# A change to a kernel

A Trainium2 kernel in raw Bass. Each change is traced through the code before it is run; then its result is given, and at the end why.

## The inputs

From the reference program:

~~~python
kernel_name = 'mk_adj_ffn_d1_adj_r2_4bbfc5'
~~~

The reference program's inputs, by name, type and shape:

~~~text
x: float32 [10000, 128]
adj: float32 [10000, 10000]
L0_gnn_item_feat: float32 [10000, 128]
L0_gnn_W_item: float32 [128, 128]
L0_gnn_b_item: float32 [128]
L0_gnn_W_user: float32 [128, 128]
L0_gnn_b_user: float32 [128]
L0_ffn_gate_w: float32 [128, 8]
L0_ffn_gate_b: float32 [8]
L0_ffn_w1: float32 [8, 128, 512]
L0_ffn_b1: float32 [8, 512]
L0_ffn_w2: float32 [8, 512, 128]
L0_ffn_b2: float32 [8, 128]
~~~

## The kernel

This version passes the check below. Parts that the changes do not touch are left out, as marked.

~~~python
from contextlib import ExitStack
import concourse.bass as bass
from concourse import mybir
ALU = mybir.AluOpType
ACT = mybir.ActivationFunctionType
AX = mybir.AxisListType
F32 = mybir.dt.float32
F32R = mybir.dt.float32r
U32 = mybir.dt.uint32
HID = 128
USERS = 10000
ITEMS = 10000
TILES = 4
TP = 125
BLOCK = TILES * TP
BLOCKS = USERS // BLOCK
FULL = ITEMS // 128
REM = ITEMS - FULL * 128
# ... lines 19 to 29 left out
EARLY = 2
assert sum(SIZES) == CHUNKS and GMAX <= 4 and BLOCKS * BLOCK == USERS
EXPERTS = 8
FF = 512
FC = FF // 128
CAP = -(-5 * USERS // (4 * EXPERTS))
SLOT_P = 98
UNIT = 4 * SLOT_P
UNITS_E = -(-CAP // UNIT)
SLOTS_E = UNITS_E * UNIT
SLOTS = EXPERTS * SLOTS_E
# ... lines 41 to 46 left out
LAG_IN, LAG_MID, LAG_Y, LAG_OUT = 1, 2, 3, 4
YRING = 4
REC = 132
C_GATE, C_RSTD, C_NB, C_TOK = 128, 129, 130, 131
# ... lines 51 to 57 left out
W2 = FC * HID + FC + 1
COLS = {}
_at = 0
for _name, _n in (("ident", 128), ("tri", TP), ("rev", TILES * EXPERTS), ("tok", 2 * TILES),
                  ("w_user", HID), ("gate_w", EXPERTS), ("gate_b", TILES * EXPERTS),
                  ("run_at", 1), ("run_no", EXPERTS), ("edge_of", EXPERTS),
                  ("starts", RUNS), ("edge_no", 1), ("edge_at", 1), ("b_user", 1),
                  ("expert_no", EXPERTS), ("unit_end", BODY)):
# ... lines 66 to 72 stand in the diff
            return ctx.enter_context(nc.sbuf_tensor(name, shape, dt))
        def sem(name):
            return ctx.enter_context(nc.semaphore(name))
        cst = sb("cst", [128, NCONST])
        def const(name, rows=128):
            a, b = COLS[name]
            return cst[0:rows, a:b]
        ident = const("ident")
# ... lines 81 to 83 left out
        h_raw = nc.alloc_sbuf_tensor_at("h_raw", [128, CHUNKS * HID], F32, offset=h_at)
        raw_at = nc.sbuf_base
        raw = sb("raw", [128, RAW, GMAX * BLOCK])
# ... lines 87 to 93 stand in the diff
        w_item, b_item = gnn[:, 0:HID], gnn[:, HID:2 * HID]
        late = sb("late", [128, 2 * TILES * REC])
        rec = late[0:TP, :].rearrange("p (q j c) -> p q j c", q=2, j=TILES)
# ... lines 97 to 100 left out
        st = sb("st", [TP, TILES, 6])
        mv = sb("mv", [TP, TILES, 2])
        ve = sb("ve", [TP, TILES])
        xst = sb("xst", [TP, TILES, 6])
        xmv = sb("xmv", [TP, TILES, 2])
        xve = sb("xve", [TP, TILES])
# ... lines 107 to 110 left out
        lg = sb("lg", [TP, TILES, EXPERTS])
# ... lines 112 to 157 left out
        def in_h_lo(at, n):
            return h_lo[:, at:at + 2 * n].rearrange("p (r n) -> p r n", r=2)
        SORT_AT = 16 * HID
# ... lines 161 to 167 left out
        order = sb("order", [1, EXPERTS], U32)
        landed_at = sb("landed_at", [1, BODY], U32)
# ... lines 170 to 176 stand in the diff
        ps_mid = [bank[0], bank[2], bank[3], bank[1]]
        ps_in, ps_y, ps_out = bank[4], bank[5], bank[6]
# ... lines 179 to 185 left out
        scattered = [sem(f"scattered{i}") for i in range(2)]
        passed_on = [sem(f"passed_on{i}") for i in range(2)]
# ... lines 188 to 200 left out
        x_var = sem("x_var")
        x_rstd = sem("x_rstd")
        x_norm = sem("x_norm")
        xl_ready = sem("xl_ready")
# ... lines 205 to 219 stand in the diff
        run_ready = sem("run_ready")
        count_done = sem("count_done")
        slots_ready = sem("slots_ready")
        dve_chain = sem("dve_chain")
# ... lines 224 to 246 left out
        class Chain:
            def __init__(self, eng, s, per):
                self.eng, self.s, self.per, self.n, self.base = eng, s, per, 0, 0
            def round(self, r):
                assert self.n in (0, self.per), (self.n, self.per)
                self.n, self.base = 0, r * self.per
            def did(self, ins):
                ins.then_inc(self.s, 1)
                self.n += 1
            def link(self, ins):
                self.did(ins)
                self.eng.wait_ge(self.s, self.base + self.n)
# ... lines 259 to 275 left out
        def has(at, lag, first=EARLY):
            return at is None or first <= at - lag < UNITS
        def is_last(b, of=1):
            return isinstance(b, int) and b >= BLOCKS - of
# ... lines 280 to 294 left out
        def _(sp):
            def load_items(g):
# ... lines 297 to 300 left out
                sp.dma_start(items[:, g % 2, 0:b - a], items_t[:, a:b]).then_inc(items_loaded[g % 2], 16)
            def body(i, q):
                b = i * 2 + q
                fixed = isinstance(b, int)
                for g in range(GROUPS):
# ... lines 306 to 315 left out
                    if last:
                        rem_b = adj_r[b] if fixed else adj_r[bass.ds(b, 1), :, :].rearrange("o p n -> (o p) n")
                        sp.dma_start(raw[0:PACK, g % RAW, n:n + BLOCK], rem_b).then_inc(raw_loaded[g % RAW], 16)
# ... lines 319 to 325 left out
            sp.dma_start(cst[:, :], consts).then_inc(consts_loaded, 16)
            sp.dma_start(gnn[:, 0:2 * HID], item_consts).then_inc(consts_loaded, 16)
# ... lines 328 to 342 left out
            def load_rec(n):
                at = expert[n // UNITS_E] * (SLOTS_E // 4) + n % UNITS_E * SLOT_P
# ... lines 345 to 347 left out
                if n < EARLY:
                    sp.wait_ge(scattered[0], ALL_OF_17)
                    sp.wait_ge(scattered[1], ALL_OF_17 - TILES * 16)
                elif n < BODY:
                    for q in range(2):
                        sp.wait_ge(scattered[q], enough[n])
                elif n == BODY:
                    for q in range(2):
                        sp.wait_ge(scattered[q], ALL_LANDED)
                sp.dma_start(recq[:, n % BODY, :, :].rearrange("p j c -> p (j c)"),
                             rec_units[bass.ds(at, SLOT_P), :]).then_inc(recq_loaded[n % BODY], 16)
            def store_last_x1():
                sp.wait_ge(x1_ready, BLOCKS)
                sp.dma_start(out[(BLOCKS - 1) * BLOCK:USERS, :].rearrange("(p j) d -> p j d", j=TILES),
                             rec[:, 1, :, 0:HID]).then_inc(stored, 16)
# ... lines 363 to 373 left out
            sp.wait_ge(passed_on[0], BLOCKS // 2 * TILES * 16)
            sp.wait_ge(passed_on[1], (BLOCKS // 2 - 1) * TILES * 16)
# ... lines 376 to 379 left out
        def _(act):
            x_rows = x.rearrange("(r j) d -> r (j d)", j=TILES)
            parts = ((0, 112), (112, TP))
# ... lines 383 to 390 stand in the diff
                m = n - HID if g == GROUPS - 1 else n
                last = nc.scalar.copy(h_hi[:, a:a + m], h_raw[:, a:a + m])
                if m < n:
                    last = nc.scalar.copy(h_hi[0:REM, a + m:a + n], h_raw[0:REM, a + m:a + n])
                last.then_inc(h_hi_ready, 1)
            def high(b, g):
                act.wait_ge(raw_loaded[g % RAW], loads(b, g))
                if not isinstance(b, int) or b > 0 or g >= HI_RING:
                    act.wait_ge(hi_used, b * GROUPS + g - HI_RING + 1)
                    act.wait_ge(lo_ready, b * GROUPS + g - HI_RING + 1)
                if g == HI_RING - 1 and (not isinstance(b, int) or b > 0):
                    act.wait_ge(lo_used, b * GROUPS)
                m, n = full_cols(g), group_cols(g)
                last = nc.scalar.copy(a_hi[:, g % HI_RING, 0:m], raw[:, g % RAW, 0:m])
                if m < n:
                    last = nc.scalar.copy(a_hi[0:PACK, g % HI_RING, m:n], raw[0:PACK, g % RAW, m:n])
                last.then_inc(hi_ready, 1)
# ... lines 408 to 442 stand in the diff
            def body(i, q):
                b = i * 2 + q
                fixed = isinstance(b, int)
                for g in range(GROUPS):
                    high(b, g)
                    if fixed and b == 0 and g + 1 < GROUPS:
# ... lines 449 to 479 stand in the diff
            blocks(act, body)
            def bias_of(k, col):
                return wb2[:, k // UNITS_E % 2, FC * HID + col:FC * HID + col + 1]
            def split_w1(i, k):
                e = i * 2 + k // UNITS_E
                act.wait_ge(weights_loaded[k // UNITS_E], (i + 1) * 32)
                if not isinstance(i, int):
                    act.wait_ge(mid_done, (e - 1) * (UNITS_E * FC))
                nc.scalar.copy(w1_hi[:, k // UNITS_E, :], wb1[:, k // UNITS_E, :]).then_inc(w1_hi_ready, 1)
            def normalize_slots(i, k):
                n = i * BODY + k
                act.wait_ge(recq_loaded[k], (i + 1) * 16)
                if not isinstance(i, int) or n >= 2:
                    act.wait_ge(x2q_turned, n - 1)
                for j in range(4):
                    last = nc.scalar.activation(x2q[:, k % 2, j, :], recq[:, k, j, 0:HID], ACT.Identity,
                                                scale=recq[:, k, j, C_RSTD:C_RSTD + 1],
                                                bias=recq[:, k, j, C_NB:C_NB + 1])
                last.then_inc(x2q_ready, 1)
            def slots_high(i, k):
                n = i * BODY + k
                act.wait_ge(x2q_turned, n + 1)
                if not isinstance(i, int) or n >= 2:
                    act.wait_ge(mid_done, (n - 1) * FC)
                nc.scalar.copy(x2q_hi[:, k % 2, :], ps_in[:, 0:UNIT]).then_inc(x2q_hi_ready, 1)
            def take_mid(i, k):
# ... lines 506 to 508 left out
                for f in range(FC):
                    act.wait_ge(mid_done, n * FC + f + 1)
                    nc.scalar.activation(hm[:, k % 2, f, :], ps_mid[f][:, 0:UNIT], ACT.Relu,
                                         bias=bias_of(k, f)).then_inc(hm_ready, 1)
            def take_y(i, k):
                n = i * BODY + k
                act.wait_ge(y_done, n + 1)
                if not isinstance(i, int) or n >= 2:
                    act.wait_ge(y_turned, n - 1)
                nc.scalar.activation(yT[:, k % 2, :], ps_y[:, 0:UNIT], ACT.Identity,
                                     bias=bias_of(k, FC)).then_inc(yT_ready, 1)
            split_w1(0, 0)
            normalize_slots(0, 0)
            normalize_slots(0, 1)
            slots_high(0, 0)
# ... lines 524 to 541 stand in the diff
                if has(at, LAG_Y):
                    take_y(i, k - LAG_Y)
            steps(act, step)
# ... lines 545 to 551 stand in the diff
            rev = const("rev", TP).rearrange("p (j e) -> p j e", j=TILES)
            gate_b = const("gate_b", TP).rearrange("p (j e) -> p j e", j=TILES)
            def each(t):
                return t[:, :].unsqueeze(2).broadcast_to([TP, TILES, EXPERTS])
            def h_bias(g):
# ... lines 557 to 559 left out
                last = v.tensor_tensor(h_raw[:, a:a + m * HID].rearrange("p (c d) -> p c d", d=HID),
                                       ps_h[g % 2][:, 0:m * HID].rearrange("p (c d) -> p c d", d=HID),
                                       b_item.unsqueeze(1).broadcast_to([128, m, HID]), ALU.add)
# ... lines 563 to 584 left out
            def variance(rows_of, stats, means, out_var, own_chain, done):
                for j in range(TILES):
                    last = v.bn_stats(stats[:, j, :], rows_of[:, j, 0:HID])
                own_chain.did(last)
                wait_on_dve(dve, own_chain.s, own_chain.base + own_chain.n)
                for j in range(TILES):
                    last = v.bn_aggr(means[:, j, :], stats[:, j, :])
                own_chain.link(last)
                v.tensor_scalar(out_var[:, :].unsqueeze(2), means[:, :, 1:2], EPS, None,
                                ALU.add).then_inc(done, 1)
            def x_variance(i, q):
# ... lines 596 to 602 stand in the diff
                    dve.wait_ge(xl_ready, b)
# ... lines 604 to 618 stand in the diff
                variance(rec[:, q, :, :], st, mv, ve, x1_chain, var_ready)
            def x1_offset(n, q):
                dve.wait_ge(rstd_ready, n + 1)
# ... lines 622 to 631 stand in the diff
            def pick(n):
                dve.wait_ge(shifted, n + 1)
                chain.link(v.scalar_tensor_tensor(out=wmask[:, :, :], in0=lgm[:, :, :], scalar=0.0, in1=rev,
                                                  op0=ALU.is_ge, op1=ALU.mult))
                chain.link(v.tensor_reduce(best[:, :], wmask[:, :, :], AX.X, ALU.max))
                chain.link(v.tensor_tensor(oh[:, :, :], rev, each(best), ALU.is_equal))
                chain.did(v.tensor_copy(run[:, 0, :], oh[:, 0, :]))
                chain.link(v.tensor_tensor(run[:, 1, :], oh[:, 0, :], oh[:, 1, :], ALU.add))
                chain.link(v.tensor_tensor(run[:, 2, :], run[:, 1, :], oh[:, 2, :], ALU.add))
                v.tensor_tensor(run[:, 3, :], run[:, 2, :], oh[:, 3, :], ALU.add).then_inc(run_ready, 1)
            def find_unused():
# ... lines 643 to 649 left out
                v.tensor_tensor(clear_runs[:, :], used[:, :], const("run_no", RUNS),
                                ALU.add).then_inc(clear_runs_ready, 1)
            def find_edges():
                dve.wait_ge(hi_used, (BLOCKS - 1) * GROUPS + 4)
                unused_chain.link(v.tensor_scalar(begun[:, :], const("starts", EDGE), edge[:, :], None, ALU.is_lt))
                unused_chain.link(v.tensor_reduce(runs_begun[:, :], begun[:, :], AX.X, ALU.add))
                unused_chain.did(v.tensor_scalar(edge_no[:, :], runs_begun[:, :], float(RUN), const("edge_no", EDGE),
                                                 ALU.mult, ALU.add))
                unused_chain.link(v.tensor_scalar(edge_slot[:, :], runs_begun[:, :], float(RUN),
                                                  const("edge_at", EDGE), ALU.mult, ALU.add))
                unused_chain.link(v.tensor_tensor(taken[:, :], edge[:, :], edge_no[:, :], ALU.is_gt))
                v.scalar_tensor_tensor(out=clear_edge[:, :], in0=taken[:, :], scalar=BEYOND,
                                       in1=edge_slot[:, :], op0=ALU.mult, op1=ALU.add).then_inc(clear_edge_ready, 1)
            def find_order():
                order_chain = Chain(dve, dve_order_chain, 10)
                at = [SORT_AT]
                def scratch(n):
                    at[0] += n
                    return h_raw[0:1, at[0] - n:at[0]]
                def by_expert(t):
                    return t.unsqueeze(1).broadcast_to([1, EXPERTS, EXPERTS])
                def by_place(t):
                    return t.unsqueeze(2).broadcast_to([1, EXPERTS, EXPERTS])
                key, rank, placed_e, kept = (scratch(EXPERTS) for _ in range(4))
                more, here, of_e, of_n = (scratch(EXPERTS * EXPERTS).rearrange("p (a b) -> p a b", a=EXPERTS)
                                          for _ in range(4))
                late_unit = scratch(BODY).rearrange("p (a b) -> p a b", a=2)
                number = const("expert_no", 1)
                dve.wait_ge(hi_used, (BLOCKS - 1) * GROUPS + 5)
                order_chain.round(0)
                order_chain.link(v.scalar_tensor_tensor(out=key, in0=cut[0:1, :], scalar=float(2 * EXPERTS),
                                                        in1=rev[0:1, 0, :], op0=ALU.mult, op1=ALU.add))
                order_chain.link(v.tensor_tensor(more, by_expert(key), by_place(key), ALU.is_gt))
                order_chain.link(v.tensor_reduce(rank, more, AX.X, ALU.add))
                order_chain.link(v.tensor_tensor(here, by_expert(rank), by_place(number), ALU.is_equal))
                order_chain.did(v.tensor_tensor(of_e, here, by_expert(number), ALU.mult))
                order_chain.link(v.tensor_tensor(of_n, here, by_expert(cut[0:1, :]), ALU.mult))
                order_chain.did(v.tensor_reduce(placed_e, of_e, AX.X, ALU.add))
                order_chain.link(v.tensor_reduce(kept, of_n, AX.X, ALU.add))
                order_chain.did(v.tensor_scalar(order[:, :], placed_e, 0.0, None, ALU.add))
                order_chain.link(v.tensor_tensor(late_unit,
                                                 const("unit_end", 1).rearrange("p (a b) -> p a b", a=2),
                                                 kept[:, 0:2].unsqueeze(2).broadcast_to([1, 2, UNITS_E]), ALU.is_gt))
                v.tensor_scalar(landed_at[:, :], late_unit.rearrange("p a b -> p (a b)"), float(TILES * 16),
                                float(ALL_OF_17), ALU.mult, ALU.add).then_inc(order_ready, 1)
# ... lines 695 to 701 left out
            def settle(n, q):
# ... lines 703 to 714 left out
                chain.did(v.scalar_tensor_tensor(out=kept_out[:, q, :], in0=drop[:, :], scalar=-BEYOND,
                                                 in1=tok[:, 1, :], op0=ALU.mult, op1=ALU.add))
                v.scalar_tensor_tensor(out=slot[:, q, :], in0=drop[:, :], scalar=BEYOND,
                                       in1=slotf[:, :], op0=ALU.mult, op1=ALU.add).then_inc(slots_ready, 1)
            def body(i, q):
                b = i * 2 + q
                fixed = isinstance(b, int)
                for g in range(GROUPS):
# ... lines 723 to 725 left out
                    if fixed and b == 0 and g + 2 < GROUPS:
                        h_bias(g + 2)
# ... lines 728 to 761 stand in the diff
                    if g == 13 and (not fixed or 0 < b < BLOCKS - 1):
                        x1_offset(b - 1, 1 - q)
                    if g == 17 and (not fixed or b < BLOCKS - 1):
                        x_variance(i + q, 1 - q)
                    if g == 19 and fixed and b == 0:
                        dve.wait_ge(h_product, GROUPS)
                        v.memset(rec[:, :, :, :], 0.0)
            v.memset(ones[:, :], 1.0).then_inc(set_up, 1)
            v.memset(counts[:, :], 0.0).then_inc(set_up, 1)
# ... lines 771 to 776 stand in the diff
            h_bias(1)
            x_variance(0, 0)
            blocks(dve, body)
            def split_w1(i, k):
                e = k // UNITS_E
                dve.wait_ge(w1_hi_ready, i * 2 + e + 1)
                v.tensor_tensor(w1_lo[:, e, :], wb1[:, e, :], w1_hi[:, e, :].bitcast(F32),
                                ALU.subtract).then_inc(w1_lo_ready, 1)
            def slots_low(i, k):
                dve.wait_ge(x2q_hi_ready, i * BODY + k + 1)
                v.tensor_tensor(x2q_lo[:, k % 2, :], ps_in[:, 0:UNIT], x2q_hi[:, k % 2, :].bitcast(F32),
                                ALU.subtract).then_inc(x2q_lo_ready, 1)
            def gate_and_add(i, k):
# ... lines 790 to 795 left out
                v.tensor_tensor(yf.rearrange("p (j d) -> p j d", j=4),
                                ps_out[0:SLOT_P, :].rearrange("p (j d) -> p j d", j=4),
                                recq[:, r, :, C_GATE:C_GATE + 1].broadcast_to([SLOT_P, 4, HID]),
                                ALU.mult).then_inc(y_gated, 1)
# ... lines 800 to 802 left out
                v.tensor_scalar(ymask[:, 0, :].bitcast(U32), yf, 0.0, 0.0, ALU.mult,
                                ALU.not_equal).then_inc(y_parts, 1)
                dve.wait_ge(y_parts, n * 3 + 1)
                v.tensor_tensor(ypos[:, 0, :], ypos[:, 0, :], yneg[:, 0, :], ALU.add).then_inc(y_parts, 1)
# ... lines 807 to 811 left out
                v.tensor_tensor(yout[:, u, :, :], yf.rearrange("p (j d) -> p j d", j=4), recq[:, r, :, 0:HID],
                                ALU.add).then_inc(yout_ready, 1)
# ... lines 814 to 823 stand in the diff
            def step(i, k, at):
                if has(at, 0) and k % UNITS_E == 0:
                    split_w1(i, k)
                if has(at, LAG_IN):
                    slots_low(i, k - LAG_IN)
                if has(at, LAG_OUT, 0):
# ... lines 830 to 832 left out
        def _(pool):
            p = nc.gpsimd
            def x_scale(b):
                pool.wait_ge(x_var, b + 1)
                if not isinstance(b, int) or b > 0:
                    pool.wait_ge(xl_ready, b)
                p.tensor_tensor(xrs[:, :], xve[:, :], neghalf[:, :], ALU.pow).then_inc(x_rstd, 1)
            def x1_scale(n, q):
                pool.wait_ge(var_ready, n + 1)
                p.tensor_tensor(rec[:, q, :, C_RSTD:C_RSTD + 1], ve[:, :].unsqueeze(2),
                                neghalf[:, :].unsqueeze(2), ALU.pow).then_inc(rstd_ready, 1)
            def scatter(m, q):
                wait_on_pool(pool, slots_ready, m + 1, q)
                for j in range(TILES):
                    p.indirect_dma_start(rec_d, bass.IndirectOffsetOnAxis(ap=slot[:, q, j:j + 1], axis=0),
                                         rec[:, q, j, :], None, bounds_check=SLOTS - 1,
                                         oob_is_err=False).then_inc(scattered[q], 16)
            def pass_on(q):
                for j in range(TILES):
                    p.indirect_dma_start(out, bass.IndirectOffsetOnAxis(ap=kept_out[:, q, j:j + 1], axis=0),
                                         rec[:, q, j, 0:HID], None, bounds_check=USERS - 1,
                                         oob_is_err=False).then_inc(passed_on[q], 16)
# ... lines 855 to 905 left out
        def _(pe):
# ... lines 907 to 916 left out
            def high_part(b, q, g):
# ... lines 918 to 921 left out
                elif g == 0 and (not fixed or b > 1):
                    pe.wait_ge(gnn_ready, b - 1)
# ... lines 924 to 932 left out
            def low_part(b, q, g):
                pe.wait_ge(lo_ready, b * GROUPS + g + 1)
                for c in range(min(SIZES[g], FULL - FIRST[g])):
                    k = FIRST[g] + c
                    last = nc.tensor.matmul(acc[q][:, 0:BLOCK], h_hi[:, k * HID:(k + 1) * HID],
                                            a_lo[:, g % RAW, c * BLOCK:(c + 1) * BLOCK],
                                            start=False, stop=False)
                if g == GROUPS - 1:
                    if isinstance(b, int) and b == 0:
                        pe.wait_ge(h_packed, 32)
                    c = FULL - FIRST[g]
                    last = nc.tensor.matmul(acc[q][:, 0:BLOCK], h_hi[0:PACK, FULL * HID:CHUNKS * HID],
                                            a_hi[0:PACK, g % HI_RING, c * BLOCK:(c + 1) * BLOCK],
                                            start=False, stop=True)
# ... lines 947 to 954 stand in the diff
            def users(b, q):
# ... lines 956 to 983 stand in the diff
                nc.tensor.matmul(ps_count, ones[:, :], counts[:, :], start=False, stop=True).then_inc(count_done, 1)
            def total(m):
# ... lines 986 to 988 left out
            def body(i, q):
                b = i * 2 + q
                fixed = isinstance(b, int)
                for g in range(GROUPS):
# ... lines 993 to 998 left out
                        low_part(b - 1, 1 - q, GROUPS - 1)
                    if g == 4 and (not fixed or b > 1):
# ... lines 1001 to 1026 stand in the diff
            def turn_slots(i, k):
                n = i * BODY + k
                pe.wait_ge(x2q_ready, n + 1)
                if not isinstance(i, int) or n > 0:
                    pe.wait_ge(x2q_lo_ready, n)
                for j in range(4):
                    last = nc.tensor.transpose(ps_in[:, j * SLOT_P:(j + 1) * SLOT_P], x2q[:, k % 2, j, :],
                                               ident[0:SLOT_P, 0:SLOT_P])
                last.then_inc(x2q_turned, 1)
            def mid(i, k, chunks=range(FC)):
                n, w = i * BODY + k, k // UNITS_E % 2
                pe.wait_ge(w1_lo_ready, i * 2 + k // UNITS_E + 1)
                pe.wait_ge(x2q_lo_ready, n + 1)
                for f in chunks:
                    if not isinstance(i, int) or n > 0:
                        pe.wait_ge(hm_ready, (n - 1) * FC + f + 1)
                    cols = slice(f * 128, (f + 1) * 128)
                    to = ps_mid[f][:, 0:UNIT]
                    nc.tensor.matmul(to, w1_hi[:, w, cols], x2q_hi[:, k % 2, :], start=True, stop=False)
                    nc.tensor.matmul(to, w1_lo[:, w, cols], x2q_hi[:, k % 2, :], start=False, stop=False)
                    nc.tensor.matmul(to, w1_hi[:, w, cols], x2q_lo[:, k % 2, :], start=False,
                                     stop=True).then_inc(mid_done, 1)
            def second(i, k, chunks=range(FC)):
                n, w = i * BODY + k, k // UNITS_E % 2
                pe.wait_ge(hm_ready, (n + 1) * FC)
                if not isinstance(i, int) or n > 0:
                    pe.wait_ge(yT_ready, n)
                for f in chunks:
                    last = nc.tensor.matmul(ps_y[:, 0:UNIT], wb2[:, w, f * HID:(f + 1) * HID], hm[:, k % 2, f, :],
                                            start=(f == 0), stop=(f == FC - 1))
                    if f == FC - 1:
                        last.then_inc(y_done, 1)
            def turn_y(i, k):
                n = i * BODY + k
                pe.wait_ge(yT_ready, n + 1)
                if not isinstance(i, int) or n > 0:
                    pe.wait_ge(y_gated, n)
                for j in range(4):
                    last = nc.tensor.transpose(ps_out[0:SLOT_P, j * HID:(j + 1) * HID],
                                               yT[:, k % 2, j * SLOT_P:(j + 1) * SLOT_P], ident)
# ... lines 1067 to 1088 stand in the diff
                if has(at, LAG_OUT, 0):
                    turn_y(i, k - LAG_OUT)
                if has(at, LAG_Y):
                    second(i, k - LAG_Y)
            steps(pe, step)
def kernel(x, adj, L0_gnn_item_feat, L0_gnn_W_item, L0_gnn_b_item, L0_gnn_W_user, L0_gnn_b_user,
           L0_ffn_gate_w, L0_ffn_gate_b, L0_ffn_w1, L0_ffn_b1, L0_ffn_w2, L0_ffn_b2):
    import numpy as np
    import concourse.bacc as bacc
    from concourse.bass_utils import run_bass_kernel_spmd
    adj_t = np.asarray(adj).reshape(BLOCKS, TP, TILES, ITEMS).transpose(0, 3, 2, 1)
    adj_m = np.ascontiguousarray(
        adj_t[:, :FULL * 128].reshape(BLOCKS, FULL, 128, TILES, TP).transpose(0, 2, 1, 3, 4)
    ).reshape(BLOCKS, 128, FULL * BLOCK)
    adj_r = np.tile(adj_t[:, FULL * 128:].reshape(BLOCKS, REM, BLOCK), (1, 3, 1))
    consts = np.zeros((128, NCONST), np.float32)
    def put(name, a):
        lo, hi = COLS[name]
# ... lines 1107 to 1115 left out
    put("gate_b", np.tile(np.asarray(L0_ffn_gate_b), (TP, TILES)))
    e = np.arange(EXPERTS)
    put("run_at", (np.arange(RUNS) * RUN).astype(np.float32)[:, None])
    put("run_no", (e[None, :] * (SLOTS_E // RUN) + np.arange(RUNS)[:, None]).astype(np.float32))
    r = np.arange(EDGE)
    put("edge_of", (r[:, None] // RUN == e[None, :]).astype(np.float32))
    put("starts", np.tile((np.arange(RUNS) * RUN).astype(np.float32), (EDGE, 1)))
    put("edge_no", (r % RUN - RUN).astype(np.float32)[:, None])
    put("edge_at", (r // RUN * SLOTS_E + r % RUN - RUN).astype(np.float32)[:, None])
    put("expert_no", e[None, :].astype(np.float32))
    unit_end = np.minimum((np.arange(UNITS_E) + 1) * UNIT, CAP)
    put("unit_end", np.tile(unit_end, BODY // UNITS_E)[None, :].astype(np.float32))
    put("b_user", np.asarray(L0_gnn_b_user).reshape(HID, 1))
    arrays = {
        "adj_m": adj_m,
# ... lines 1131 to 1136 stand in the diff
        "w1": np.ascontiguousarray(np.asarray(L0_ffn_w1)),
        "w2": np.concatenate([
            np.asarray(L0_ffn_w2).reshape(EXPERTS, FC, 128, HID).transpose(0, 2, 1, 3).reshape(EXPERTS, 128, FC * HID),
            np.asarray(L0_ffn_b1).reshape(EXPERTS, FC, 128).transpose(0, 2, 1),
            np.asarray(L0_ffn_b2).reshape(EXPERTS, HID, 1)], axis=2),
# ... lines 1142 to 1145 left out
    rec_d = nc.dram_tensor("records", (SLOTS, REC), F32, kind="Internal").ap()
# ... lines 1147 to 1150 left out
~~~

## The check

Each version is built for the chip and then run in the instruction-level simulator with its race detector on. The run must end, and the outputs must be finite and agree with the reference within bounds. A version can fail by a data race, a semaphore race, a deadlock, NaN or inf, wrong values, a read of memory that it has not written, or a refusal by the build. The simulator fills memory that was never written with NaN and refuses most reads of bytes that still belong to an earlier tile.

## Change 1, to the kernel above

~~~diff
--- before.py
+++ after.py
@@ -66,7 +66,7 @@
     COLS[_name] = (_at, _at + _n)
     _at += _n
 NCONST = _at
-def build(nc, adj_m, adj_r, items_t, x, consts, item_consts, w1, w2, rec_d, out):
+def build(nc, adj_m, adj_r, items_t, x, x_t, consts, item_consts, w1, w2, rec_d, out):
     ctx = ExitStack()
     with ctx:
         def sb(name, shape, dt=F32):
@@ -87,7 +87,8 @@
         a_lo = nc.alloc_sbuf_tensor_at("a_lo", [128, RAW, GMAX * BLOCK], F32R, offset=raw_at)
         a_hi = sb("a_hi", [128, HI_RING, GMAX * BLOCK], F32R)
         zeros = h_raw[:, 0:RUN * REC]
-        xb = sb("xb", [TP, 2, TILES, HID])
+        xb = sb("xb", [TP, TILES, HID])
+        xT = sb("xT", [128, BLOCK])
         rows = sb("rows", [TP, TILES, HID])
         colsT = sb("colsT", [128, BLOCK])
         gnn = sb("gnn", [128, BLOCK])
@@ -170,7 +171,8 @@
         bank = [ctx.enter_context(nc.psum_tensor(f"bank{i}", [128, 512], F32)) for i in range(8)]
         acc = bank[0:2]
         ps_gnn, ps_x, _, ps_h0, ps_h1 = bank[2:7]
-        ps_logit = bank[7][0:TP, 2 * EXPERTS:(2 + TILES) * EXPERTS].rearrange("p (j e) -> p j e", j=TILES)
+        ps_logit, ps_logit_last = (t[0:TP, 2 * EXPERTS:(2 + TILES) * EXPERTS].rearrange("p (j e) -> p j e", j=TILES)
+                                   for t in (bank[4], bank[7]))
         ps_count = bank[7][0:TP, 0:EXPERTS]
         ps_total = bank[7][0:TP, EXPERTS:2 * EXPERTS]
         ps_h = [ps_h0, ps_h1]
@@ -205,15 +207,17 @@
         xl_turned = sem("xl_turned")
         xlT_ready = sem("xlT_ready")
         users_done = sem("users_done")
+        xT_loaded = sem("xT_loaded")
+        gate_mean_set = sem("gate_mean_set")
+        gate_mean_done = sem("gate_mean_done")
+        gate_centred = sem("gate_centred")
         gnn_ready = sem("gnn_ready")
-        gnn_turned = sem("gnn_turned")
+        x1T_ready = sem("x1T_ready")
+        x1_turned = sem("x1_turned")
         x1_ready = sem("x1_ready")
         var_ready = sem("var_ready")
         rstd_ready = sem("rstd_ready")
         norm_ready = sem("norm_ready")
-        x2_ready = sem("x2_ready")
-        x2_turned = sem("x2_turned")
-        x2T_ready = sem("x2T_ready")
         logits_done = sem("logits_done")
         shifted = sem("shifted")
         exp_done = sem("exp_done")
@@ -383,8 +387,10 @@
             def load_x(i, q):
                 b = i * 2 + q
                 for lo, hi in parts:
-                    act.dma_start(xb[lo:hi, q, :, :].rearrange("p j d -> p (j d)"),
+                    act.dma_start(xb[lo:hi, :, :].rearrange("p j d -> p (j d)"),
                                   x_rows[bass.ds(b * TP + lo, hi - lo), :]).then_inc(x_loaded[q], 16)
+            def load_xT(b):
+                act.dma_start(xT[:, :], x_t[bass.ds(b, 1), :, :].rearrange("o p n -> (o p) n")).then_inc(xT_loaded, 16)
             def h_high(g):
                 act.wait_ge(h_biased, g + 1)
                 a, n = FIRST[g] * HID, SIZES[g] * HID
@@ -408,35 +414,31 @@
             def take_gnn(n, q):
                 act.wait_ge(lo_used, (n + 1) * GROUPS)
                 if not isinstance(n, int) or n > 0:
-                    act.wait_ge(gnn_turned, n)
-                nc.scalar.activation(gnn[:, 0:BLOCK], acc[q][:, 0:BLOCK], ACT.Identity,
+                    act.wait_ge(logits_done, n)
+                    act.wait_ge(x1_turned, n)
+                nc.scalar.activation(gnn[:, 0:BLOCK], acc[q][:, 0:BLOCK], ACT.Relu,
                                      bias=const("b_user")).then_inc(gnn_ready, 1)
-            def normalize_x(b, q):
+            def take_x1(n, q, pairs):
+                act.wait_ge(x1_turned, n + 1)
+                if not isinstance(n, int) or n > 1:
+                    act.wait_ge(scattered[q], pairs * (TILES * 16))
+                    act.wait_ge(passed_on[q], pairs * (TILES * 16))
+                turned = ps_out if is_last(n) else ps_gnn
+                nc.scalar.copy(rec[:, q, :, 0:HID],
+                               turned[0:TP, :].rearrange("p (j d) -> p j d", j=TILES)).then_inc(x1_ready, 1)
+            def normalize_x(b):
                 act.wait_ge(x_norm, b + 1)
-                if not isinstance(b, int) or b > 1:
-                    act.wait_ge(x2_turned, b if is_last(b) else b - 1)
+                if not isinstance(b, int) or b > 0:
+                    act.wait_ge(xl_turned, b)
                 for j in range(TILES):
-                    last = nc.scalar.activation(rows[:, j, :], xb[:, q, j, :], ACT.Identity,
+                    last = nc.scalar.activation(rows[:, j, :], xb[:, j, :], ACT.Identity,
                                                 scale=xrs[:, j:j + 1], bias=xnb[:, j:j + 1])
                 last.then_inc(xl_ready, 1)
             def take_xl(b):
                 act.wait_ge(xl_turned, b + 1)
-                if not isinstance(b, int) or b > 1:
-                    act.wait_ge(logits_done, b if is_last(b) else b - 1)
+                if not isinstance(b, int) or b > 0:
+                    act.wait_ge(users_done, b)
                 nc.scalar.copy(colsT[:, :], ps_x[:, 0:BLOCK]).then_inc(xlT_ready, 1)
-            def normalize_x1(n, q):
-                act.wait_ge(norm_ready, n + 1)
-                act.wait_ge(xl_turned, n + 1 if is_last(n, 2) else n + 2)
-                for j in range(TILES):
-                    last = nc.scalar.activation(rows[:, j, :], rec[:, q, j, 0:HID], ACT.Identity,
-                                                scale=rec[:, q, j, C_RSTD:C_RSTD + 1],
-                                                bias=rec[:, q, j, C_NB:C_NB + 1])
-                last.then_inc(x2_ready, 1)
-            def take_x2(n):
-                act.wait_ge(x2_turned, n + 1)
-                act.wait_ge(users_done, n + 1 if is_last(n, 2) else n + 2)
-                turned = ps_out if is_last(n) else ps_x
-                nc.scalar.copy(colsT[:, :], turned[:, 0:BLOCK]).then_inc(x2T_ready, 1)
             def exps(m):
                 act.wait_ge(shifted, m + 1)
                 nc.scalar.activation(ex[:, :, :], lgm[:, :, :], ACT.Exp).then_inc(exp_done, 1)
@@ -449,31 +451,25 @@
                         h_high(g + 1)
                     if g == 4 and (not fixed or b > 0):
                         take_gnn(b - 1, 1 - q)
-                    if g == 6 and not is_last(b):
-                        normalize_x(b, q)
+                    if g == 6:
+                        normalize_x(b)
                     if g == 7 and (not fixed or b > 1):
                         exps(b - 2)
-                    if g == 11 and not is_last(b):
+                    if g == 8 and not is_last(b):
+                        act.wait_ge(xl_ready, b + 1)
+                        load_x(i + q, 1 - q)
+                    if g == 6 and is_last(b):
+                        take_x1(b - 1, 0, i + q - 1)
+                    if g == 10 and (not fixed or 0 < b < BLOCKS - 1):
+                        take_x1(b - 1, 1 - q, i + q - 1)
+                    if g == 11 and is_last(b):
+                        exps(b - 1)
+                    if g == 11:
                         take_xl(b)
-                    if fixed and b == 0 and g == 12:
-                        load_x(0, 1)
-                    if g == 13 and (not fixed or 0 < b < BLOCKS - 1):
-                        act.wait_ge(x1_ready, b)
-                        load_x(i + q, 1 - q)
-                    if g == 15 and (not fixed or 0 < b < BLOCKS - 1):
-                        normalize_x1(b - 1, 1 - q)
-                    if g == 19 and (not fixed or 0 < b < BLOCKS - 1):
-                        take_x2(b - 1)
-                    if is_last(b):
-                        if g == 10:
-                            normalize_x1(b - 1, 0)
-                        if g == 12:
-                            take_x2(b - 1)
-                            normalize_x(b, 1)
-                        if g == 14:
-                            take_xl(b)
-                        if g == 16:
-                            exps(b - 1)
+                    if g == 13:
+                        if not fixed or b > 0:
+                            act.wait_ge(x1T_ready, b)
+                        load_xT(b)
             load_x(0, 0)
             act.wait_ge(consts_loaded, 32)
             h_high(0)
@@ -524,18 +520,18 @@
             slots_high(0, 1)
             take_gnn(BLOCKS - 1, 1)
             take_mid(0, 0)
+            take_x1(BLOCKS - 1, 1, BLOCKS // 2 - 1)
             take_mid(0, 1)
-            normalize_x1(BLOCKS - 1, 1)
             take_y(0, 0)
-            take_x2(BLOCKS - 1)
             exps(BLOCKS - 1)
+            normalize_slots(0, 2)
             take_y(0, 1)
             def step(i, k, at):
                 if has(at, 0) and k % UNITS_E == 0:
                     split_w1(i, k)
                 if has(at, LAG_IN):
                     slots_high(i, k - LAG_IN)
-                if has(at, 0):
+                if has(at, 0, EARLY + 1):
                     normalize_slots(i, k)
                 if has(at, LAG_MID):
                     take_mid(i, k - LAG_MID)
@@ -545,7 +541,7 @@
         @block.vector
         def _(dve):
             v = nc.vector
-            chain = Chain(dve, dve_chain, 21)
+            chain = Chain(dve, dve_chain, 22)
             x_chain = Chain(dve, x_chain_done, 2)
             x1_chain = Chain(dve, x1_chain_done, 2)
             unused_chain = Chain(dve, dve_unused_chain, 9)
@@ -596,7 +592,7 @@
                 b = i * 2 + q
                 x_chain.round(b)
                 dve.wait_ge(x_loaded[q], (i + 1) * 32)
-                variance(xb[:, q, :, :], xst, xmv, xve, x_chain, x_var)
+                variance(xb[:, :, :], xst, xmv, xve, x_chain, x_var)
             def x_offset(b):
                 dve.wait_ge(x_rstd, b + 1)
                 if not isinstance(b, int) or b > 0:
@@ -604,15 +600,10 @@
                 v.scalar_tensor_tensor(out=xnb[:, :].unsqueeze(2), in0=xmv[:, :, 0:1], scalar=-1.0,
                                        in1=xrs[:, :].unsqueeze(2), op0=ALU.mult,
                                        op1=ALU.mult).then_inc(x_norm, 1)
-            def add_x(n, q, pairs):
-                dve.wait_ge(gnn_turned, n + 1)
-                if not isinstance(n, int) or n > 1:
-                    dve.wait_ge(scattered[q], pairs * (TILES * 16))
-                    dve.wait_ge(passed_on[q], pairs * (TILES * 16))
-                v.scalar_tensor_tensor(out=rec[:, q, :, 0:HID],
-                                       in0=(ps_out if is_last(n) else ps_gnn)[0:TP, :].rearrange("p (j d) -> p j d", j=TILES),
-                                       scalar=0.0,
-                                       in1=xb[:, q, :, :], op0=ALU.max, op1=ALU.add).then_inc(x1_ready, 1)
+            def add_x(n):
+                dve.wait_ge(gnn_ready, n + 1)
+                dve.wait_ge(xT_loaded, (n + 1) * 16)
+                v.tensor_tensor(gnn[:, :], gnn[:, :], xT[:, :], ALU.add).then_inc(x1T_ready, 1)
             def x1_variance(n, q):
                 x1_chain.round(n)
                 dve.wait_ge(x1_ready, n + 1)
@@ -622,10 +613,14 @@
                 v.scalar_tensor_tensor(out=rec[:, q, :, C_NB:C_NB + 1], in0=mv[:, :, 0:1], scalar=-1.0,
                                        in1=rec[:, q, :, C_RSTD:C_RSTD + 1], op0=ALU.mult,
                                        op1=ALU.mult).then_inc(norm_ready, 1)
-            def choose(n):
+            def choose(n, q):
                 chain.round(n)
                 dve.wait_ge(logits_done, n + 1)
-                chain.link(v.tensor_tensor(lg[:, :, :], ps_logit, gate_b, ALU.add))
+                dve.wait_ge(rstd_ready, n + 1)
+                raw_logit = ps_logit_last if is_last(n) else ps_logit
+                chain.link(v.tensor_tensor(lg[:, :, :], raw_logit, rec[:, q, :, C_RSTD:C_RSTD + 1].broadcast_to(
+                    [TP, TILES, EXPERTS]), ALU.mult))
+                chain.link(v.tensor_tensor(lg[:, :, :], lg[:, :, :], gate_b, ALU.add))
                 chain.did(v.tensor_scalar(tok[:, :, :], tok[:, :, :], float(BLOCK), None, ALU.add))
                 chain.link(v.tensor_reduce(mx[:, :], lg[:, :, :], AX.X, ALU.max))
                 v.tensor_tensor(lgm[:, :, :], lg[:, :, :], each(mx), ALU.subtract).then_inc(shifted, 1)
@@ -728,34 +723,32 @@
                     if g == 1:
                         x_offset(b)
                     if g == 2 and (not fixed or b > 1):
-                        choose(b - 2)
+                        choose(b - 2, q)
                     if g == 3 and (not fixed or b > 1):
                         pick(b - 2)
                     if is_last(b):
-                        if g == 5:
-                            add_x(b - 1, 0, i + q - 1)
+                        if g == 4:
+                            add_x(b - 1)
                         if g == 6:
                             x1_variance(b - 1, 0)
-                        if g == 8:
+                            find_edges()
+                        if g == 9:
                             x1_offset(b - 1, 0)
-                        if g == 9:
-                            find_edges()
+                            choose(b - 1, 0)
                         if g == 10:
-                            find_order()
-                        if g == 13:
-                            choose(b - 1)
-                        if g == 14:
                             pick(b - 1)
-                        if g == 16:
+                        if g == 12:
                             assign(b - 1, 0)
                             settle(b - 1, 0)
+                        if g == 14:
+                            find_order()
                     if g == 7 and (not fixed or b > 1):
                         assign(b - 2, q)
                     if g == 8 and (not fixed or b > 1):
                         settle(b - 2, q)
+                    if g == 5 and (not fixed or 0 < b < BLOCKS - 1):
+                        add_x(b - 1)
                     if g == 10 and (not fixed or 0 < b < BLOCKS - 1):
-                        add_x(b - 1, 1 - q, i + q - 1)
-                    if g == 11 and (not fixed or 0 < b < BLOCKS - 1):
                         x1_variance(b - 1, 1 - q)
                     if g == 12 and fixed and b == BLOCKS - 2:
                         find_unused()
@@ -771,6 +764,9 @@
             v.memset(neghalf[:, :], -0.5).then_inc(set_up, 1)
             dve.wait_ge(consts_loaded, 32)
             v.tensor_copy(tok[:, :, :].rearrange("p a j -> p (a j)"), const("tok", TP)).then_inc(set_up, 1)
+            v.memset(colsT[:, 0:HID], 1.0 / HID).then_inc(gate_mean_set, 1)
+            dve.wait_ge(gate_mean_done, 1)
+            v.tensor_tensor(const("gate_w"), const("gate_w"), ps_x[:, 0:EXPERTS], ALU.subtract).then_inc(gate_centred, 1)
             dve.wait_ge(set_up, 4)
             h_bias(0)
             h_low(0)
@@ -814,10 +810,10 @@
             split_w1(0, 0)
             slots_low(0, 0)
             slots_low(0, 1)
-            add_x(BLOCKS - 1, 1, BLOCKS // 2 - 1)
+            add_x(BLOCKS - 1)
             x1_variance(BLOCKS - 1, 1)
             x1_offset(BLOCKS - 1, 1)
-            choose(BLOCKS - 1)
+            choose(BLOCKS - 1, 1)
             pick(BLOCKS - 1)
             assign(BLOCKS - 1, 1)
             settle(BLOCKS - 1, 1)
@@ -947,8 +943,8 @@
                 last.then_inc(lo_used, 1)
             def turn_x(b):
                 pe.wait_ge(xl_ready, b + 1)
-                if not isinstance(b, int) or b > 1:
-                    pe.wait_ge(x2T_ready, b if is_last(b) else b - 1)
+                if not isinstance(b, int) or b > 0:
+                    pe.wait_ge(xlT_ready, b)
                 for j in range(TILES):
                     last = nc.tensor.transpose(ps_x[:, j * TP:(j + 1) * TP], rows[:, j, :], ident[0:TP, 0:TP])
                 last.then_inc(xl_turned, 1)
@@ -956,28 +952,23 @@
                 pe.wait_ge(xlT_ready, b + 1)
                 nc.tensor.matmul(acc[q][:, 0:BLOCK], const("w_user"), colsT[:, :], start=False,
                                  stop=False).then_inc(users_done, 1)
-            def turn_gnn(n):
-                pe.wait_ge(gnn_ready, n + 1)
+            def logits(n):
+                pe.wait_ge(x1T_ready, n + 1)
+                if not isinstance(n, int) or n > 0:
+                    pe.wait_ge(shifted, n)
+                to = ps_logit_last if is_last(n) else ps_logit
+                for j in range(TILES):
+                    last = nc.tensor.matmul(to[:, j, :], gnn[:, j * TP:(j + 1) * TP], const("gate_w"),
+                                            start=True, stop=True)
+                last.then_inc(logits_done, 1)
+            def turn_x1(n):
                 if not isinstance(n, int) or n > 0:
                     pe.wait_ge(x1_ready, n)
                 turned = ps_out if is_last(n) else ps_gnn
                 for j in range(TILES):
                     last = nc.tensor.transpose(turned[0:TP, j * HID:(j + 1) * HID], gnn[:, j * TP:(j + 1) * TP],
                                                ident)
-                last.then_inc(gnn_turned, 1)
-            def turn_x2(n):
-                pe.wait_ge(x2_ready, n + 1)
-                pe.wait_ge(xlT_ready, n + 1 if is_last(n, 2) else n + 2)
-                turned = ps_out if is_last(n) else ps_x
-                for j in range(TILES):
-                    last = nc.tensor.transpose(turned[:, j * TP:(j + 1) * TP], rows[:, j, :], ident[0:TP, 0:TP])
-                last.then_inc(x2_turned, 1)
-            def logits(n):
-                pe.wait_ge(x2T_ready, n + 1)
-                for j in range(TILES):
-                    last = nc.tensor.matmul(ps_logit[:, j, :], colsT[:, j * TP:(j + 1) * TP], const("gate_w"),
-                                            start=True, stop=True)
-                last.then_inc(logits_done, 1)
+                last.then_inc(x1_turned, 1)
             def count(m):
                 pe.wait_ge(run_ready, m + 1)
                 nc.tensor.matmul(ps_count, const("tri", TP), run[:, 3, :], start=True, stop=False)
@@ -1001,26 +992,15 @@
                         if fixed and b == BLOCKS - 2:
                             total(b - 2)
                         count(b - 2)
-                    if g == 6 and (not fixed or 0 < b < BLOCKS - 1):
-                        turn_gnn(b - 1)
-                    if g == 8 and not is_last(b):
+                    if g == (2 if is_last(b) else 5) and (not fixed or b > 0):
+                        logits(b - 1)
+                        turn_x1(b - 1)
+                    if g == 8:
                         turn_x(b)
                     if g == 14:
                         users(b, q)
-                    if g == 17 and (not fixed or 0 < b < BLOCKS - 1):
-                        turn_x2(b - 1)
-                    if g == 19 and (not fixed or 0 < b < BLOCKS - 1):
-                        logits(b - 1)
                     if is_last(b):
-                        if g == 1:
-                            turn_gnn(b - 1)
-                        if g == 8:
-                            turn_x2(b - 1)
                         if g == 9:
-                            logits(b - 1)
-                        if g == 10:
-                            turn_x(b)
-                        if g == 13:
                             count(b - 1)
                         if g >= GROUPS - EARLY:
                             turn_slots(0, g - GROUPS + EARLY)
@@ -1067,22 +1047,27 @@
                 last.then_inc(y_turned, 1)
             pe.wait_ge(consts_loaded, 32)
             pe.wait_ge(set_up, 4)
+            pe.wait_ge(gate_mean_set, 1)
+            nc.tensor.matmul(ps_x[:, 0:EXPERTS], colsT[:, 0:HID], const("gate_w"), start=True,
+                             stop=True).then_inc(gate_mean_done, 1)
+            pe.wait_ge(gate_centred, 1)
             h_chunks(0)
             h_chunks(1)
             blocks(pe, body)
             low_part(BLOCKS - 1, 1, GROUPS - 1)
-            mid(0, 0, range(0, 2))
-            turn_gnn(BLOCKS - 1)
-            mid(0, 0, range(2, FC))
+            mid(0, 0, range(0, 3))
+            pe.wait_ge(gnn_ready, BLOCKS)
+            mid(0, 0, range(3, FC))
+            logits(BLOCKS - 1)
+            turn_x1(BLOCKS - 1)
             mid(0, 1)
             second(0, 0)
-            turn_x2(BLOCKS - 1)
             second(0, 1, range(0, 2))
-            logits(BLOCKS - 1)
+            count(BLOCKS - 1)
+            turn_slots(0, 2)
             second(0, 1, range(2, FC))
-            count(BLOCKS - 1)
             def step(i, k, at):
-                if has(at, LAG_IN):
+                if has(at, LAG_IN, EARLY + 1):
                     turn_slots(i, k - LAG_IN)
                 if has(at, LAG_MID):
                     mid(i, k - LAG_MID)
@@ -1131,6 +1116,8 @@
         "adj_r": adj_r,
         "items_t": np.ascontiguousarray(np.asarray(L0_gnn_item_feat).T),
         "x": np.ascontiguousarray(np.asarray(x)),
+        "x_t": np.ascontiguousarray(np.asarray(x).reshape(BLOCKS, TP, TILES, HID).transpose(0, 3, 2, 1)
+                                    ).reshape(BLOCKS, HID, BLOCK),
         "consts": consts,
         "item_consts": np.concatenate([np.asarray(L0_gnn_W_item).T, np.tile(np.asarray(L0_gnn_b_item), (128, 1))],
                                       axis=1),
~~~

### Trace

1. The hunks in order.
 - `build` and `arrays` gain `x_t`.
 - `xb` loses its pair index; `xT` [128, 500] is new.
 - `ps_logit` moves to bank 4; block 19 uses bank 7.
 - Semaphores: four removed, six added.
 - ACT: `load_xT`; `take_gnn` applies Relu; `take_x1` is new; the x1 normalisation is removed; schedule moves.
 - DVE: `add_x` works in place on `gnn`; `choose` scales by rstd; the chain becomes 22; `gate_w` is centred; `find_edges` and `find_order` move.
 - PE: `logits` and `turn_x1` read `gnn`.
 - Tail: `mid` is split 3+1; slot unit 2 is turned early.

2. Algebra. Logits were ((x1 - mean)·rstd)@W + b. The memset 1/128 as stationary gives every output row the column mean of `gate_w`. Hence x1@(W - colmean) = x1@W - mean(x1)·sum(W), then rstd and `gate_b` follow. It agrees exactly except for fp32 rounding. Relu now precedes the add of x, as the old `max` with 0 did. `x_t` is transposed (0,3,2,1), so its columns are (j, p), the order of `adj_t`. The dict order adj_m, adj_r, items_t, x, x_t, consts matches the signature.

3. Start-up. DVE makes all four `set_up` increments before `gate_mean_set`; PE waits for 4, then 1, and multiplies into bank 3. DVE waits for `gate_mean_done`, reads one PSUM operand and writes `gate_w`. PE waits for `gate_centred` before anything else. The first ACT write of `colsT` needs `xl_turned` 1, which is later on PE. There is no cycle, and no unordered write.

4. Can the single `xb` be overwritten early? `load_x` for b+1 at g 8 waits for `xl_ready` b+1. That follows `normalize_x(b)`, which follows `x_norm` and so the statistics. Block 0 loads `x_loaded[1]` to 32; block 1 loads `x_loaded[0]` to 64; block 18 loads the last. `x_variance` expects (i+1)*32. Closed.

5. `xT`: block b issues its load at g 13 after `x1T_ready` ≥ b, so `add_x(b-1)` has read the old one. `add_x(n)` wants 16(n+1). In block 19 the wait is for 19, supplied by DVE at g 4. One transfer is in flight per wait, so increments cannot be mistaken.

6. `gnn`: `take_gnn(n)` waits for `logits_done` n and `x1_turned` n, covering both PE readers. `add_x` waits for `gnn_ready` n+1. `logits` waits for `x1T_ready` n+1, and `turn_x1` follows on the same queue. `take_gnn(0)` waits for `lo_used` GROUPS, after all h work has used `b_item`.

7. `rec`: ACT writes it after `scattered` and `passed_on` reach `pairs`. For b=3, n=2, pairs=1; for b=18, n=17, pairs=8; for b=19, n=18, pairs=9; in the tail n=19, pairs=9. Each equals the number of earlier blocks of that parity. `take_x1(0)` also follows the memset of `rec`, since `x1T_ready` 1 comes later on DVE. `choose(n, q)` waits for `rstd_ready` n+1, and Pool's next write of that slot is two blocks later, behind `var_ready`.

8. Bank 4: `logits(n)` waits for `shifted` n, so the previous `choose` has read it. `turn_slots(0,0)` and `turn_slots(0,1)` write it in the last two groups of block 19; PE has by then passed `count(18)` with `run_ready` 19, after `choose(18)` read bank 4. Bank 7: `logits(19)` follows `x1T_ready` 20, issued by DVE after `assign(18)`; `count(19)` waits for `run_ready` 20, after `choose(19)`. The first matmul of a group clears bits, not data, and no group is left open there (the Trainium skill, PSUM page). Closed.

9. `colsT`, `rows`, bank 3: `take_xl(b)` waits for `users_done` b, `normalize_x(b)` for `xl_turned` b, `turn_x(b)` for `xlT_ready` b. Each buffer now has one user per block, and the waits match.

10. Can block 19 deadlock? PE at g 2 waits for `x1T_ready` 19, issued at DVE g 4 behind ACT `take_gnn(18)` at g 4. The removed code held PE at g 1 for that same ACT step, with one group less consumed, so the ring depths suffice for ACT reaching g 4. `shifted` 18 comes at DVE g 2. PE then reaches g 4 `count(17)`, with `pick(17)` at DVE g 3. `find_edges` at DVE g 6 wants PE's high part of g 3, reachable now. PE `count(18)` at g 9 waits for `pick(18)` at DVE g 10, one group ahead, as 13 and 14 were. `choose(18)` at DVE g 9 needs `rstd_ready` 19, from ACT `take_x1(18)` at g 6 and DVE variance at g 6. `exps(18)` at g 11 precedes `assign` at g 12. `find_order` moves later to g 14; its SP consumer's position is in omitted lines, so nothing is claimed about it.

11. Middle block: ACT g 4, DVE g 5, PE g 5 after its high part. ACT g 10 takes `x1_turned` b; DVE g 10 needs it. PE does not wait on that until the next block. No cycle.

12. Tail banks: `mid` f 0 to 2 uses banks 0, 2, 3. Bank 0 was read before `x1T_ready` 19, bank 2 before `run_ready` 19, bank 3 before `xlT_ready` 20. Bank 1 waits for `gnn_ready` 20. Bank 6 holds turned x1; `turn_y(0)` waits for `yT_ready` 1, and ACT issues `take_x1(19)` before `take_y(0,0)`.

13. Tail order: `normalize_slots(0,2)` may need the scatters of block 19. Those need `count(19)` and `exps(19)`; both are placed before the waits on unit 2, on PE and ACT. `turn_slots(0,2)` then feeds on `x2q_ready` 3 and `x2q_lo_ready` 2. The steps skip unit 2: ACT starts at 3, PE at `at`-1 = 3; `slots_high(0,2)` still runs at `at` 3. Each unit is done once.

14. Counts: `choose` has exactly one more link, so 21 becomes 22. `xb` shrinks by 2048 bytes per partition and `xT` adds 2000; two semaphores more net. The broadcast of the rstd column has the form of the gate multiply, and each DVE op has at most one PSUM input.

15. Weighing. The riskiest access is the last logits in bank 7 beside the counts, closed by `pe.wait_ge(x1T_ready, n + 1)` and `run_ready`. What remains is rounding in the expert choice and omitted lines around `order_ready` and overlays. The printed lines forecast a pass.

Verdict before the run: it passes the check (chance of passing: 80 in 100).

### Result

The version passed the check. It also gave the right result on a Trainium2 chip.

## Why change 1 passed

A near version failed with a data race:

~~~text
PsumBankConflict: PSUM bank conflict (core 0): DVE READ(bank2) and the earlier Activation READ(bank2) both use PSUM bank 2, partitions 0-31, and nothing orders them: the earlier instruction is Activation instruction #71 and engine DVE is only synchronized with Activation instructions through #70.
Prior Instruction I-1375 : ACT TensorCopy wait:S[x1_turned]>=1 out=[dt.float32@late_set:[[1056, 125], [132, 4], [1, 128]]] in=[dt.float32@bank2_set:[[512, 125], [1, 512]]]  update:S[x1_ready]++1
Current Instruction I-2894 : DVE BNStats wait:S[x1_turned]>=1 out=[dt.float32@st_set:[[24, 125], [1, 6]]] in=[dt.float32@bank2_set:[[512, 125], [1, 128]]] 
~~~

From that version to this one (the hunks that bear on the fault; 5 others are left out):

~~~diff
--- before.py
+++ after.py
@@ -604,9 +605,8 @@
                 dve.wait_ge(xT_loaded, (n + 1) * 16)
                 v.tensor_tensor(gnn[:, :], gnn[:, :], xT[:, :], ALU.add).then_inc(x1T_ready, 1)
-            def x1_variance(n):
+            def x1_variance(n, q):
                 x1_chain.round(n)
-                dve.wait_ge(x1_turned, n + 1)
-                turned = ps_out if is_last(n) else ps_gnn
-                variance(turned[0:TP, :].rearrange("p (j d) -> p j d", j=TILES), st, mv, ve, x1_chain, var_ready)
+                dve.wait_ge(x1_ready, n + 1)
+                variance(rec[:, q, :, :], st, mv, ve, x1_chain, var_ready)
             def x1_offset(n, q):
                 dve.wait_ge(rstd_ready, n + 1)
@@ -730,5 +731,5 @@
                             add_x(b - 1)
                         if g == 6:
-                            x1_variance(b - 1)
+                            x1_variance(b - 1, 0)
                             find_edges()
                         if g == 9:
@@ -749,5 +750,5 @@
                         add_x(b - 1)
                     if g == 10 and (not fixed or 0 < b < BLOCKS - 1):
-                        x1_variance(b - 1)
+                        x1_variance(b - 1, 1 - q)
                     if g == 12 and fixed and b == BLOCKS - 2:
                         find_unused()
@@ -811,5 +812,5 @@
             slots_low(0, 1)
             add_x(BLOCKS - 1)
-            x1_variance(BLOCKS - 1)
+            x1_variance(BLOCKS - 1, 1)
             x1_offset(BLOCKS - 1, 1)
             choose(BLOCKS - 1, 1)
~~~

The easiest place to break is the turned x1 in bank 2. The change adds an ACT reader, `take_x1`, which copies `ps_gnn` into `rec` and increments `x1_ready`.

DVE needs the same values for the statistics. Here `x1_variance` keeps `dve.wait_ge(x1_ready, n + 1)` and passes `rec[:, q, :, :]`, so it starts after ACT's copy and reads SBUF. ACT is then the only reader of the turned x1 in PSUM, and `turn_x1` rewrites bank 2 only after `pe.wait_ge(x1_ready, n)`.

The near version used `dve.wait_ge(x1_turned, n + 1)` and took the statistics from `turned`. Both printed instructions wait for `x1_turned>=1`: ACT TensorCopy I-1375 and DVE BNStats I-2894. Both read bank2, and the message says that nothing orders them.

The deciding rule is that two engines may not be in one bank and quadrant together, reads included. The message states it, and the Trainium skill's PSUM page measures it on trn2. The near version on a chip: not run.

The change to the kernel has two other protections: logits now use bank 4 except for the last block, and `pe.wait_ge(gnn_ready, BLOCKS)` precedes the last `mid` chunk, which writes bank 1. The message concerns neither.

The trace in hindsight. The forecast was right. 

Steps 8 and 12 closed the bank moves, and step 7 the pair counts: 1, 8, 9 and 9 recount correctly. Step 1's four semaphores removed, six added, and step 14's 2048 against 2000 bytes also recount.

The trace did not ask whether two engines could read bank 2 at once after `turn_x1`. Step 10 only mentions the path from `take_x1(18)` to the variance, step 12 only that bank 2 was read before `run_ready` 19, and step 15 named bank 7 as riskiest. That `x1_variance` waits for `x1_ready` and reads `rec`, not bank 2, was left unstated.

Step 10 rested on the unprinted ring depths and left the SP consumer open. Step 8 leaned on the left-out body of `assign`, and step 13 on the left-out lines that set `enough` for the record loads. The pass and the correct chip result settle those doubts for this version, the rounding of expert choices included, on the inputs run.

To carry over. When a change adds a second engine's read of a PSUM tile, check that the two readers are ordered with each other, not merely both after the writer; here DVE waits for ACT's copy and reads the SBUF result.
